# Re-staggered five-engine software pipeline: hidden-state transpose and hi/lo split moved a tile earlier, LoRA gather earlier, block-0 residual add moved to the end of the output sum

A Trainium2 kernel in raw Bass, reviewed for correctness before it was run.

## The reference

~~~python
import numpy as np
import jax
import jax.numpy as jnp
def _softmax(x, axis=-1):
    return jax.nn.softmax(x, axis=axis)
def _gelu(x):
    return jax.nn.gelu(x, approximate=True)
def _silu(x):
    return jax.nn.silu(x)
def _sigmoid(x):
    return jax.nn.sigmoid(x)
def _layernorm(x, axis=-1, eps=1e-05):
    m = jnp.mean(x, axis=axis, keepdims=True)
    v = jnp.var(x, axis=axis, keepdims=True)
    return (x - m) / jnp.sqrt(v + eps)
def _scatter_add(tgt, idx, src, axis=0):
    return tgt.at[idx].add(src)
def _segment_sum(src, seg, n):
    return jax.ops.segment_sum(src, seg, n)
kernel_name = 'mk_lm_tower_d1_tok_ids2048_r4_3f160b'
def setup_inputs(seed: int=0):
    np.random.seed(seed)
    _w = jnp.asarray
    def _rec_inputs():
        import jax
        import jax.numpy as jnp
        _rk = jax.random.key(seed)
        x = jax.random.randint(jax.random.fold_in(_rk, 1), (16, 512), 0, 31999, jnp.int32)
        return x
    x = _rec_inputs()
    def _L0_tok_setup():
        import jax, jax.numpy as jnp
        import numpy as np
        VOCAB = 8000
        D = 512
        RANK = 16
        ALPHA = 32
        SCALING = ALPHA / RANK
        BATCH, SEQ = (4, 1024)
        key = jax.random.key(seed)
        k1, k2, k3, k4 = jax.random.split(key, 4)
        x = jax.random.randint(k1, (BATCH, SEQ), 0, VOCAB, dtype=jnp.int64 if jax.config.jax_enable_x64 else jnp.int32)
        embed_weight = jax.random.normal(k2, (VOCAB, D), dtype=jnp.float32)
        lora_A = jax.random.normal(k3, (VOCAB, RANK), dtype=jnp.float32) * 0.01
        lora_B = jax.random.normal(k4, (RANK, D), dtype=jnp.float32)
        return {'x': x, 'embed_weight': embed_weight, 'lora_A': lora_A, 'lora_B': lora_B}
    _L0_tok_all = _L0_tok_setup()
    _L0_tok_in = {k: v for k, v in _L0_tok_all.items() if k in ('embed_weight', 'lora_A', 'lora_B')}
    del _L0_tok_all
    def _L0_attn_setup():
        import jax, jax.numpy as jnp
        import numpy as np
        ETA = 0.01
        ALPHA = 0.95
        THRESHOLD = 1.0
        B, S, IN, OUT = (4, 512, 512, 512)
        def _reference_tuple_inner(x, W, target_W, delta_W):
            y = jnp.einsum('bsi,oi->bso', x, W + delta_W)
            predicted = jnp.einsum('bsi,oi->bso', x, target_W)
            teach = y - predicted
            surprise = jnp.mean(jnp.linalg.norm(teach, axis=-1))
            denom = jnp.float32(B * S)
            delta = jnp.einsum('bso,bsi->oi', teach, x) / denom
            new_delta_W = jnp.where(surprise > THRESHOLD, ALPHA * delta_W + ETA * delta, delta_W)
            return (y, new_delta_W)
        key = jax.random.key(seed)
        k1, k2, k3, k4 = jax.random.split(key, 4)
        bound = 1.0 / np.sqrt(IN)
        x = jax.random.normal(k1, (B, S, IN), dtype=jnp.float32)
        W = jax.random.uniform(k2, (OUT, IN), jnp.float32, -bound, bound)
        target_W = jax.random.uniform(k3, (OUT, IN), jnp.float32, -bound, bound)
        delta_W = 0.01 * jax.random.normal(k4, (OUT, IN), dtype=jnp.float32)
        return {'x': x, 'W': W, 'target_W': target_W, 'delta_W': delta_W}
    _L0_attn_all = _L0_attn_setup()
    _L0_attn_in = {k: v for k, v in _L0_attn_all.items() if k in ('W', 'target_W', 'delta_W')}
    del _L0_attn_all
    def _L0_ffn_setup():
        import jax, jax.numpy as jnp
        import numpy as np
        BLOCK = 128
        MAXVAL = 448.0
        def _quant_dequant(x_flat):
            xb = x_flat.reshape(-1, BLOCK)
            s = jnp.max(jnp.abs(xb), axis=1, keepdims=True) / MAXVAL
            q = (xb / s).astype(jnp.float8_e4m3fn)
            return (q.astype(jnp.float32) * s).reshape(x_flat.shape)
        key = jax.random.key(seed)
        k1, k2 = jax.random.split(key)
        B, T, D, OUT = (4, 1024, 512, 512)
        x = jax.random.normal(k1, (B, T, D), dtype=jnp.float32)
        limit = float(np.sqrt(6.0 / (D + OUT)))
        weight = jax.random.uniform(k2, (OUT, D), minval=-limit, maxval=limit, dtype=jnp.float32)
        return {'x': x, 'weight': weight}
    _L0_ffn_all = _L0_ffn_setup()
    _L0_ffn_in = {k: v for k, v in _L0_ffn_all.items() if k in ('weight',)}
    del _L0_ffn_all
    return {'x': x, 'L0_tok_embed_weight': _L0_tok_in['embed_weight'], 'L0_tok_lora_A': _L0_tok_in['lora_A'], 'L0_tok_lora_B': _L0_tok_in['lora_B'], 'L0_attn_W': _L0_attn_in['W'], 'L0_attn_target_W': _L0_attn_in['target_W'], 'L0_attn_delta_W': _L0_attn_in['delta_W'], 'L0_ffn_weight': _L0_ffn_in['weight']}
def reference(x, L0_tok_embed_weight, L0_tok_lora_A, L0_tok_lora_B, L0_attn_W, L0_attn_target_W, L0_attn_delta_W, L0_ffn_weight):
    import jax
    import jax.numpy as jnp
    def _L0_tok_ref(x, embed_weight, lora_A, lora_B):
        import jax, jax.numpy as jnp
        import numpy as np
        VOCAB = 8000
        D = 512
        RANK = 16
        ALPHA = 32
        SCALING = ALPHA / RANK
        BATCH, SEQ = (4, 1024)
        base = embed_weight[x]
        lora = jnp.einsum('bsr,rd->bsd', lora_A[x], lora_B) * SCALING
        return base + lora
    def _L0_attn_ref(x, W, target_W, delta_W):
        import jax, jax.numpy as jnp
        import numpy as np
        ETA = 0.01
        ALPHA = 0.95
        THRESHOLD = 1.0
        B, S, IN, OUT = (4, 512, 512, 512)
        def _reference_tuple_inner(x, W, target_W, delta_W):
            y = jnp.einsum('bsi,oi->bso', x, W + delta_W)
            predicted = jnp.einsum('bsi,oi->bso', x, target_W)
            teach = y - predicted
            surprise = jnp.mean(jnp.linalg.norm(teach, axis=-1))
            denom = jnp.float32(B * S)
            delta = jnp.einsum('bso,bsi->oi', teach, x) / denom
            new_delta_W = jnp.where(surprise > THRESHOLD, ALPHA * delta_W + ETA * delta, delta_W)
            return (y, new_delta_W)
        return _reference_tuple_inner(x, W, target_W, delta_W)[0]
    def _L0_ffn_ref(x, weight):
        import jax, jax.numpy as jnp
        import numpy as np
        BLOCK = 128
        MAXVAL = 448.0
        def _quant_dequant(x_flat):
            xb = x_flat.reshape(-1, BLOCK)
            s = jnp.max(jnp.abs(xb), axis=1, keepdims=True) / MAXVAL
            q = (xb / s).astype(jnp.float8_e4m3fn)
            return (q.astype(jnp.float32) * s).reshape(x_flat.shape)
        B, T, D = x.shape
        x_deq = _quant_dequant(x.reshape(-1)).reshape(B * T, D)
        w_deq = _quant_dequant(weight.reshape(-1)).reshape(weight.shape)
        out = x_deq @ w_deq.T
        return out.reshape(B, T, -1)
    h = _L0_tok_ref(x, L0_tok_embed_weight, L0_tok_lora_A, L0_tok_lora_B)
    h = h + _L0_attn_ref(_layernorm(h, axis=-1), L0_attn_W, L0_attn_target_W, L0_attn_delta_W)
    h = h + _L0_ffn_ref(_layernorm(h, axis=-1), L0_ffn_weight)
    return h
_drawn_inputs = setup_inputs
def setup_inputs(seed=0):
    import zlib
    import numpy as np
    out = dict(_drawn_inputs(seed))
    spreads = {}
    factors = {}
    for name, (base, spread) in spreads.items():
        noise = np.random.default_rng([zlib.crc32(name.encode()), seed]).standard_normal(out[name].shape)
        drawn = base * np.exp(spread * noise) if base else spread * noise
        out[name] = jnp.asarray(drawn.astype(out[name].dtype))
    for name, factor in factors.items():
        out[name] = (out[name] * factor).astype(out[name].dtype)
    return out
~~~

## The kernel before

This version passed the check below.

~~~python
from contextlib import ExitStack
import concourse.bass as bass
from concourse import mybir
P = 128
ALU = mybir.AluOpType
ACT = mybir.ActivationFunctionType
AX = mybir.AxisListType
F32 = mybir.dt.float32
F32R = mybir.dt.float32r
BF16 = mybir.dt.bfloat16
I32 = mybir.dt.int32
LORA_SCALING = 2.0
EPS = 1e-5
FP8_MAX = 448.0
FP8_BITS = 4
FP8_SUBNORMAL_STEP = 2.0**-9
LIFT = 2.0 ** (24 - FP8_BITS)
RASTER_FLOOR = 1.5 * 2.0**23 * FP8_SUBNORMAL_STEP
def token_tower(
    nc: bass.Bass,
    x: bass.AP,
    embed: bass.AP,
    lora_a: bass.AP,
    lora_b: bass.AP,
    attn_w: bass.AP,
    attn_delta: bass.AP,
    ffn_w: bass.AP,
    out: bass.AP,
):
    V, D = embed.shape
    R = lora_a.shape[1]
    KC = D // P
    x_flat = x.rearrange("b s -> (b s)")
    TILES = x_flat.shape[0] // P
    PAIRS = TILES // 2
    assert 8 * R == P
    x_dram = x_flat.rearrange("(p i) -> p i", i=TILES)
    out_dram = out.rearrange("b s d -> (b s) d").rearrange("(p i) d -> p i d", i=TILES)
    with ExitStack() as ctx:
        def sb(name, shape, dt=F32):
            return ctx.enter_context(nc.sbuf_tensor(name, shape, dt))
        def psum(name):
            return ctx.enter_context(nc.psum_tensor(name, [P, D], F32))
        def sem(name):
            return ctx.enter_context(nc.semaphore(name))
        ident = sb("ident", [P, P])
        neg_ident_r = sb("neg_ident_r", [P, P], F32R)
        ident_b = sb("ident_b", [P, P], BF16)
        neg_ident_b = sb("neg_ident_b", [P, P], BF16)
        minus_half = sb("minus_half", [P, 1])
        ones = sb("ones", [P, 2 * 2 * R])
        ids_raw = sb("ids_raw", [P, TILES], I32)
        ids_wrap = sb("ids_wrap", [P, TILES])
        ids_sum = sb("ids_sum", [P, TILES])
        ids = sb("ids", [P, TILES], I32)
        lora_b8 = sb("lora_b8", [P, D])
        lora_bh = sb("lora_bh", [P, D], F32R)
        lora_bs = sb("lora_bs", [P, D], F32R)
        wa_in = sb("wa_in", [P, KC, D])
        wd_in = sb("wd_in", [P, KC, D])
        wa_sum = sb("wa_sum", [P, KC])
        wf_in = sb("wf_in", [P, KC, D])
        wf_max = sb("wf_max", [P, KC * KC])
        wf_scale = sb("wf_scale", [P, KC * KC])
        wf_inv = sb("wf_inv", [P, KC * KC])
        wf_v = sb("wf_v", [P, KC, D])
        wf_abs = sb("wf_abs", [P, KC, D], BF16)
        wf_raster = sb("wf_raster", [P, KC, D], BF16)
        wf_t = sb("wf_t", [P, KC, D])
        wf_q = sb("wf_q", [P, KC, D])
        wf_deq = sb("wf_deq", [P, KC, D])
        wa_hi = sb("wa_hi", [P, KC, D], F32R)
        wa_lo = sb("wa_lo", [P, KC, D], F32R)
        wf_hi = sb("wf_hi", [P, KC, D], F32R)
        wf_lo = sb("wf_lo", [P, KC, D], F32R)
        ids_base = sb("ids_base", [P, 2], I32)
        ids_lora = sb("ids_lora", [P, 2], I32)
        base = [sb(f"base{u}", [P, D]) for u in range(2)]
        a_rows = sb("a_rows", [P, 2, R])
        a_split = sb("a_split", [P, 2, 4, R], F32R)
        a_t = sb("a_t", [P, P], F32R)
        h0 = [sb(f"h0_{u}", [P, D]) for u in range(2)]
        sum0 = [sb(f"sum0_{u}", [P, 1]) for u in range(2)]
        ssq0 = [sb(f"ssq0_{u}", [P, 1]) for u in range(2)]
        var0 = [sb(f"var0_{u}", [P, 1]) for u in range(2)]
        rstd0 = [sb(f"rstd0_{u}", [P, 1]) for u in range(2)]
        hi_t = [sb(f"hi_t{u}", [P, KC, P], F32R) for u in range(2)]
        lo_t = [sb(f"lo_t{u}", [P, KC, P], F32R) for u in range(2)]
        h1 = [sb(f"h1_{u}", [P, D]) for u in range(2)]
        sum1 = [sb(f"sum1_{u}", [P, 1]) for u in range(2)]
        cen = sb("cen", [P, D])
        ssq1 = [sb(f"ssq1_{u}", [P, 1]) for u in range(2)]
        var1 = [sb(f"var1_{u}", [P, 1]) for u in range(2)]
        rstd1 = [sb(f"rstd1_{u}", [P, 1]) for u in range(2)]
        bmax = [sb(f"bmax{u}", [P, KC]) for u in range(2)]
        binv = sb("binv", [P, KC])
        v = sb("v", [P, D])
        v_abs = sb("v_abs", [P, D], BF16)
        raster = sb("raster", [P, D], BF16)
        bscale = [sb(f"bscale{u}", [P, KC]) for u in range(2)]
        q_t = sb("q_t", [P, KC, P], F32R)
        part0 = sb("part0", [P, D])
        acc0 = sb("acc0", [P, D])
        outb = [sb(f"outb{u}", [P, D]) for u in range(2)]
        junk = sb("junk", [P, D], BF16)
        junk1 = sb("junk1", [P, D], BF16)
        lora_ps = psum("lora_ps")
        ht_ps = psum("ht_ps")
        y_ps = psum("y_ps")
        qt_ps = psum("qt_ps")
        ffn_ps = [psum(f"ffn_ps{b}") for b in range(KC)]
        banks = [lora_ps, ht_ps, y_ps, qt_ps, *ffn_ps]
        ids_landed, attn_landed, ffn_landed, lorab_landed = map(
            sem, ("ids_landed", "attn_landed", "ffn_landed", "lorab_landed"))
        zeroed, neg_ready, consts_ready, ids_step, ids_ready = map(
            sem, ("zeroed", "neg_ready", "consts_ready", "ids_step", "ids_ready"))
        lorab_hi, lorab_ready = map(sem, ("lorab_hi", "lorab_ready"))
        wa_step, wa_centred, wf_step, wf_abs_ready, wf_deq_ready = map(
            sem, ("wa_step", "wa_centred", "wf_step", "wf_abs_ready", "wf_deq_ready"))
        w_turned, w_hi_ready, w_lo_ready = map(sem, ("w_turned", "w_hi_ready", "w_lo_ready"))
        base_landed = [sem(f"base_landed{u}") for u in range(2)]
        a_landed = sem("a_landed")
        ids_set, ids_lora_set = sem("ids_set"), sem("ids_lora_set")
        a_hi_ready, a_split_ready = sem("a_hi_ready"), sem("a_split_ready")
        at_turned, at_ready = sem("at_turned"), sem("at_ready")
        lora_ready, h0_ready, ssq0_ready, var0_ready, rstd0_ready = map(
            sem, ("lora_ready", "h0_ready", "ssq0_ready", "var0_ready", "rstd0_ready"))
        ht_ready, hi_ready, rest_ready, lo_ready, y_ready = map(
            sem, ("ht_ready", "hi_ready", "rest_ready", "lo_ready", "y_ready"))
        h1_ready, cen_ready, ssq1_ready, var1_ready, rstd1_ready = map(
            sem, ("h1_ready", "cen_ready", "ssq1_ready", "var1_ready", "rstd1_ready"))
        bmax_ready, binv_ready, v_ready, v_abs_ready, raster_ready, bscale_ready = map(
            sem, ("bmax_ready", "binv_ready", "v_ready", "v_abs_ready", "raster_ready", "bscale_ready"))
        qt_turned, qt_ready = sem("qt_turned"), sem("qt_ready")
        ffn_ready = [sem(f"ffn_ready{b}") for b in range(KC)]
        part0_ready, acc_ready = sem("part0_ready"), sem("acc_ready")
        added = [acc_ready] + [sem(f"added{b}") for b in range(1, KC)]
        out_ready = added[-1]
        stored = [sem(f"stored{u}") for u in range(2)]
        def tile(k, u, d=0):
            return k + (u + d) // 2, (u + d) % 2
        def exists(k, u):
            return not isinstance(k, int) or 0 <= 2 * k + u < TILES
        def wait(eng, s, value):
            if not isinstance(value, int) or value > 0:
                eng.wait_ge(s, value)
        FIRST, LAST = -4, TILES
        LOOP = (1, PAIRS - 2)
        def steps(eng, step, before=None):
            for i in range(FIRST, 2 * LOOP[0]):
                if before:
                    before(i)
                step(i // 2, i % 2)
            with eng.Fori(*LOOP) as k:
                step(k, 0)
                step(k, 1)
            for i in range(2 * LOOP[1], LAST + 1):
                step(i // 2, i % 2)
        block = ctx.enter_context(nc.Block())
        @block.sync
        def _(sp):
            sp.dma_start(ids_raw[:], x_dram).then_inc(ids_landed, 16)
            for g in range(P // R):
                sp.dma_start(lora_b8[g * R:(g + 1) * R, :], lora_b).then_inc(lorab_landed, 16)
            sp.dma_start(wa_in[:], attn_w.rearrange("(c p) k -> p c k", p=P)).then_inc(attn_landed, 16)
            sp.dma_start(wd_in[:], attn_delta.rearrange("(c p) k -> p c k", p=P)).then_inc(attn_landed, 16)
            sp.dma_start(wf_in[:], ffn_w.rearrange("(c p) k -> p c k", p=P)).then_inc(ffn_landed, 16)
            def step(k, u):
                k, u = tile(k, u, -1)
                if exists(k, u):
                    wait(sp, out_ready, 2 * k + u + 1)
                    sp.dma_start(out_dram[:, bass.ds(2 * k + u, 1), :], outb[u][:].unsqueeze(1))\
                      .then_inc(stored[u], 16)
            steps(sp, step)
            for u in range(2):
                sp.wait_ge(stored[u], 16 * PAIRS)
        @block.gpsimd
        def _(pool):
            n = 0
            for t, fill in ((ident, 1.0), (ident_b, 1.0), (neg_ident_b, -1.0)):
                n += 1
                pool.memset(t[:], 0.0).then_inc(zeroed, 1)
                pool.wait_ge(zeroed, n)
                if t is ident:
                    pool.affine_select(out=neg_ident_r[:], in_=ident[:], compare_op=ALU.not_equal, fill=-1.0, base=0,
                                       pattern=[[-1, P]], channel_multiplier=1).then_inc(neg_ready, 1)
                    pool.wait_ge(neg_ready, 1)
                pool.affine_select(out=t[:], in_=t[:], compare_op=ALU.not_equal, fill=fill, base=0,
                                   pattern=[[-1, P]], channel_multiplier=1).then_inc(consts_ready, 1)
            pool.memset(minus_half[:], -0.5).then_inc(consts_ready, 1)
            pool.memset(ones[:], 1.0).then_inc(consts_ready, 1)
            pool.wait_ge(consts_ready, 5)
            pool.wait_ge(ids_ready, 1)
            def step(k, u):
                kn, un = tile(k, u, 1)
                if exists(kn, un):
                    wait(pool, var0_ready, 2 * kn + un + 1)
                    wait(pool, h1_ready, 2 * kn + un - 1)
                    pool.tensor_tensor(rstd0[un][:], var0[un][:], minus_half[:], ALU.pow).then_inc(rstd0_ready, 1)
                kg, ug = tile(k, u, 3)
                if exists(kg, ug):
                    pool.tensor_copy(ids_base[:, ug:ug + 1], ids[:, bass.ds(2 * kg + ug, 1)]).then_inc(ids_set, 1)
                lora_pair = u == 0 and exists(k + 2, 0)
                if lora_pair:
                    pool.tensor_copy(ids_lora[:], ids[:, bass.ds(2 * k + 4, 2)]).then_inc(ids_lora_set, 1)
                kp, up = tile(k, u, -1)
                if exists(kg, ug):
                    wait(pool, ids_set, 2 * kg + ug + 1)
                if lora_pair:
                    wait(pool, ids_lora_set, k + 3)
                if exists(kp, up):
                    wait(pool, bscale_ready, 2 * kp + up - 1)
                    wait(pool, var1_ready, 2 * kp + up + 1)
                    pool.tensor_tensor(rstd1[up][:], var1[up][:], minus_half[:], ALU.pow).then_inc(rstd1_ready, 1)
                if exists(kg, ug):
                    pool.indirect_dma_start(base[ug][:], None, embed,
                                            bass.IndirectOffsetOnAxis(ap=ids_base[:, ug:ug + 1], axis=0))\
                        .then_inc(base_landed[ug], 16)
                if lora_pair:
                    for t in range(2):
                        pool.indirect_dma_start(a_rows[:, t, :], None, lora_a,
                                                bass.IndirectOffsetOnAxis(ap=ids_lora[:, t:t + 1], axis=0))\
                            .then_inc(a_landed, 16)
                if exists(kp, up):
                    wait(pool, part0_ready, 2 * kp + up + 1)
                    wait(pool, added[1], 2 * kp + up)
                    pool.tensor_tensor(acc0[:], h1[up][:], part0[:], ALU.add).then_inc(added[0], 1)
                q = k + 2
                if u == 1 and exists(q, 0):
                    wait(pool, a_landed, 32 * q + 32)
                    wait(pool, at_turned, q)
                    rows = a_rows[:].unsqueeze(2)
                    pool.tensor_tensor(a_split[:, :, 0:1, :], rows, ones4.unsqueeze(2), ALU.mult).then_inc(a_hi_ready, 1)
                    wait(pool, a_hi_ready, q + 1)
                    pool.tensor_tensor(a_split[:, :, 1:2, :], rows, a_split[:, :, 0:1, :].bitcast(F32),
                                       ALU.subtract)
                    pool.tensor_tensor(a_split[:, :, 3:4, :], rows, a_split[:, :, 0:1, :].bitcast(F32),
                                       ALU.subtract)
                    pool.tensor_tensor(a_split[:, :, 2:3, :], rows, ones4.unsqueeze(2), ALU.mult)\
                        .then_inc(a_split_ready, 1)
            ones4 = ones[:, 0:2 * R].rearrange("p (t r) -> p t r", t=2)
            steps(pool, step)
        @block.scalar
        def _(act):
            def hi_of_weight(n, hi, c):
                act.wait_ge(w_turned, n + 1)
                act.activation(hi[:, c, :], banks[n][:], ACT.Copy, scale=1.0 / D if n < KC else 1.0)\
                   .then_inc(w_hi_ready, 1)
            for c in range(KC):
                hi_of_weight(c, wa_hi, c)
            def step(k, u):
                kn, un = tile(k, u, 1)
                kp, up = tile(k, u, -1)
                if exists(kn, un):
                    t = 2 * kn + un
                    wait(act, y_ready, t - 1)
                    wait(act, ht_ready, t + 1)
                    act.activation(hi_t[un][:].rearrange("p c t -> p (c t)"), ht_ps[:], ACT.Copy)\
                       .then_inc(hi_ready, 1)
                if exists(kp, up):
                    t = 2 * kp + up
                    wait(act, raster_ready, t)
                    wait(act, v_ready, t + 1)
                    act.activation(v_abs[:], v[:], ACT.Abs, scale=LIFT).then_inc(v_abs_ready, 1)
                    wait(act, var1_ready, t - 1)
                    wait(act, cen_ready, t + 1)
                    act.activation(junk1[:], cen[:], ACT.Square, accum_out=ssq1[up][:]).then_inc(ssq1_ready, 1)
                if u == 0 and exists(k + 1, 0):
                    wait(act, lora_ready, 2 * (k + 1))
                    wait(act, at_turned, k + 2)
                    act.activation(a_t[:], lora_ps[:, 0:P], ACT.Copy).then_inc(at_ready, 1)
                if exists(kn, un):
                    t = 2 * kn + un
                    wait(act, var0_ready, t - 1)
                    wait(act, h0_ready, t + 1)
                    act.activation(junk[:], h0[un][:], ACT.Square, bias=sum0[un][:], scale=-float(D),
                                   accum_out=ssq0[un][:]).then_inc(ssq0_ready, 1)
                if exists(kp, up):
                    t = 2 * kp + up
                    wait(act, ffn_ready[KC - 1], t)
                    wait(act, qt_turned, t + 1)
                    act.activation(q_t[:].rearrange("p c t -> p (c t)"), qt_ps[:], ACT.Copy).then_inc(qt_ready, 1)
                if exists(kn, un):
                    t = 2 * kn + un
                    wait(act, rest_ready, t + 1)
                    act.activation(lo_t[un][:].rearrange("p c t -> p (c t)"), ht_ps[:], ACT.Copy)\
                       .then_inc(lo_ready, 1)
                if exists(kp, up):
                    t = 2 * kp + up
                    wait(act, added[0], t)
                    wait(act, bscale_ready, t + 1)
                    wait(act, ffn_ready[0], t + 1)
                    act.activation(part0[:], ffn_ps[0][:], ACT.Copy, scale=bscale[up][:, 0:1])\
                       .then_inc(part0_ready, 1)
            def before(i):
                if i == 0:
                    act.wait_ge(wf_step, 3)
                    act.activation(wf_abs[:], wf_v[:], ACT.Abs, scale=LIFT).then_inc(wf_abs_ready, 1)
                    for c in range(KC):
                        hi_of_weight(KC + c, wf_hi, c)
            steps(act, step, before)
        @block.tensor
        def _(pe):
            pe.wait_ge(consts_ready, 5)
            def turn_weight(ready, w, first):
                pe.wait_ge(ready, 1)
                for c in range(KC):
                    for o in range(KC):
                        last = pe.transpose(banks[first + c][:, o * P:(o + 1) * P], w[:, o, c * P:(c + 1) * P], ident[:])
                    last.then_inc(w_turned, 1)
            turn_weight(wa_centred, wa_in, 0)
            def step(k, u):
                kn, un = tile(k, u, 1)
                kp, up = tile(k, u, -1)
                kl, ul = tile(k, u, 2)
                if exists(kn, un):
                    t = 2 * kn + un
                    wait(pe, lo_ready, t)
                    wait(pe, h0_ready, t + 1)
                    for c in range(KC):
                        last = pe.matmul(ht_ps[:, c * P:(c + 1) * P], h0[un][:, c * P:(c + 1) * P], ident[:],
                                         is_transpose=True, start=(c == 0), stop=False, skip_group_check=True)
                    last.then_inc(ht_ready, 1)
                if u == 0 and exists(k + 1, 0):
                    wait(pe, h0_ready, 2 * (k + 1))
                    wait(pe, a_split_ready, k + 2)
                    pe.transpose(lora_ps[:, 0:P], a_split[:].bitcast(F32).rearrange("p t s r -> p (t s r)"), ident[:])\
                      .then_inc(at_turned, 1)
                if exists(k, u):
                    wait(pe, h1_ready, 2 * k + u)
                    wait(pe, hi_ready, 2 * k + u + 1)
                    for c in range(KC):
                        pe.matmul(y_ps[:], hi_t[u][:, c, :], wa_hi[:, c, :], start=(c == 0), stop=False)
                        pe.matmul(y_ps[:], hi_t[u][:, c, :], wa_lo[:, c, :], start=False, stop=False)
                if exists(kp, up):
                    t = 2 * kp + up
                    wait(pe, qt_ready, t)
                    wait(pe, v_ready, t + 1)
                    wait(pe, raster_ready, t + 1)
                    for c in range(KC):
                        cs = slice(c * P, (c + 1) * P)
                        pe.matmul(qt_ps[:, cs], raster[:, cs], neg_ident_b[:], start=True, stop=False)
                        pe.matmul(qt_ps[:, cs], v[:, cs], ident[:], is_transpose=True, start=False, stop=False)
                        last = pe.matmul(qt_ps[:, cs], raster[:, cs], ident_b[:], start=False, stop=True)
                    last.then_inc(qt_turned, 1)
                if exists(kn, un):
                    wait(pe, hi_ready, 2 * kn + un + 1)
                    pe.matmul(ht_ps[:], neg_ident_r[:], hi_t[un][:].rearrange("p c t -> p (c t)"),
                              start=False, stop=True, skip_group_check=True).then_inc(rest_ready, 1)
                if exists(k, u):
                    wait(pe, lo_ready, 2 * k + u + 1)
                    for c in range(KC):
                        last = pe.matmul(y_ps[:], lo_t[u][:, c, :], wa_hi[:, c, :], start=False, stop=(c == KC - 1))
                    last.then_inc(y_ready, 1)
                if exists(kl, ul):
                    wait(pe, h0_ready, 2 * kl + ul)
                    wait(pe, at_ready, kl + 1)
                    rows = slice(ul * 4 * R, (ul + 1) * 4 * R)
                    pe.matmul(lora_ps[:], a_t[rows, :], lora_bs[rows, :], start=True, stop=True)\
                      .then_inc(lora_ready, 1)
                if exists(kp, up):
                    t = 2 * kp + up
                    for b in range(KC):
                        if b == 0:
                            wait(pe, part0_ready, t)
                            wait(pe, qt_ready, t + 1)
                        else:
                            wait(pe, added[b], t)
                        pe.matmul(ffn_ps[b][:], q_t[:, b, :], wf_hi[:, b, :], start=True, stop=False)
                        pe.matmul(ffn_ps[b][:], q_t[:, b, :], wf_lo[:, b, :], start=False, stop=True)\
                          .then_inc(ffn_ready[b], 1)
            def before(i):
                if i == FIRST:
                    pe.wait_ge(w_lo_ready, KC)
                    pe.wait_ge(lorab_ready, 1)
                if i == 0:
                    turn_weight(wf_deq_ready, wf_deq, KC)
                if i == 1:
                    pe.wait_ge(w_lo_ready, 2 * KC)
            steps(pe, step, before)
        @block.vector
        def _(dve):
            dve.wait_ge(ids_landed, 16)
            dve.tensor_scalar(ids_wrap[:], ids_raw[:], 0.0, float(V), ALU.is_lt, ALU.mult).then_inc(ids_step, 1)
            dve.wait_ge(ids_step, 1)
            dve.tensor_tensor(ids_sum[:], ids_raw[:], ids_wrap[:], ALU.add).then_inc(ids_step, 1)
            dve.wait_ge(ids_step, 2)
            dve.tensor_scalar(ids[:], ids_sum[:], float(V - 1), 0.0, ALU.min, ALU.max).then_inc(ids_ready, 1)
            dve.wait_ge(lorab_landed, 16 * (P // R))
            dve.tensor_scalar(lora_bh[:], lora_b8[:], LORA_SCALING, None, ALU.mult).then_inc(lorab_hi, 1)
            dve.wait_ge(lorab_hi, 1)
            for g in range(4):
                rows = slice(32 * g, 32 * (g + 1))
                if g % 2 == 0:
                    last = dve.tensor_copy(lora_bs[rows, :], lora_bh[rows, :].bitcast(F32))
                else:
                    last = dve.scalar_tensor_tensor(out=lora_bs[rows, :], in0=lora_b8[rows, :], scalar=LORA_SCALING,
                                                    in1=lora_bh[rows, :].bitcast(F32), op0=ALU.mult,
                                                    op1=ALU.subtract)
            last.then_inc(lorab_ready, 1)
            dve.wait_ge(attn_landed, 32)
            dve.tensor_tensor(wd_in[:], wa_in[:], wd_in[:], ALU.add).then_inc(wa_step, 1)
            dve.wait_ge(wa_step, 1)
            dve.tensor_reduce(wa_sum[:], wd_in[:], AX.X, ALU.add).then_inc(wa_step, 1)
            dve.wait_ge(wa_step, 2)
            for c in range(KC):
                last = dve.tensor_scalar(wa_in[:, c, :], wd_in[:, c, :], float(D), wa_sum[:, c:c + 1],
                                         ALU.mult, ALU.subtract)
            last.then_inc(wa_centred, 1)
            def lo_of_weight(n, hi, lo, c):
                dve.wait_ge(w_hi_ready, n + 1)
                dve.scalar_tensor_tensor(out=lo[:, c, :], in0=banks[n][:], scalar=1.0 / D if n < KC else 1.0,
                                         in1=hi[:, c, :].bitcast(F32), op0=ALU.mult, op1=ALU.subtract)\
                   .then_inc(w_lo_ready, 1)
            for c in range(KC):
                lo_of_weight(c, wa_hi, wa_lo, c)
            def blocks(t):
                return t.rearrange("p c (b k) -> p (c b) k", k=P)
            def ffn_weight():
                done = 0
                def then(ins):
                    nonlocal done
                    done += 1
                    ins.then_inc(wf_step, 1)
                    dve.wait_ge(wf_step, done)
                def spread(t):
                    return t[:].unsqueeze(2).to_broadcast([P, KC * KC, P])
                dve.wait_ge(ffn_landed, 16)
                then(dve.tensor_reduce(wf_max[:], blocks(wf_in[:]), AX.X, ALU.max, apply_absolute_value=True))
                dve.tensor_scalar(wf_scale[:], wf_max[:], 1.0 / FP8_MAX, None, ALU.mult)
                then(dve.reciprocal(wf_inv[:], wf_max[:]))
                then(dve.scalar_tensor_tensor(out=blocks(wf_v[:]), in0=blocks(wf_in[:]), scalar=FP8_MAX,
                                              in1=spread(wf_inv), op0=ALU.mult, op1=ALU.mult))
                dve.wait_ge(wf_abs_ready, 1)
                then(dve.tensor_scalar(wf_raster[:], wf_abs[:], RASTER_FLOOR, None, ALU.max))
                then(dve.tensor_tensor(wf_t[:], wf_raster[:], wf_v[:], ALU.subtract))
                then(dve.tensor_tensor(wf_q[:], wf_raster[:], wf_t[:], ALU.subtract))
                dve.tensor_tensor(blocks(wf_deq[:]), blocks(wf_q[:]), spread(wf_scale), ALU.mult)\
                   .then_inc(wf_deq_ready, 1)
                for c in range(KC):
                    lo_of_weight(KC + c, wf_hi, wf_lo, c)
            def before(i):
                if i == 0:
                    ffn_weight()
            def step(k, u):
                kn, un = tile(k, u, 1)
                kp, up = tile(k, u, -1)
                kl, ul = tile(k, u, 2)
                if exists(kp, up):
                    t = 2 * kp + up
                    wait(dve, rstd1_ready, t - 1)
                    wait(dve, ssq1_ready, t + 1)
                    dve.tensor_scalar(var1[up][:], ssq1[up][:], float(D) ** -3, EPS, ALU.mult, ALU.add)\
                       .then_inc(var1_ready, 1)
                if exists(kn, un):
                    t = 2 * kn + un
                    wait(dve, rstd0_ready, t - 1)
                    wait(dve, ssq0_ready, t + 1)
                    dve.tensor_scalar(var0[un][:], ssq0[un][:], float(D) ** -3, EPS, ALU.mult, ALU.add)\
                       .then_inc(var0_ready, 1)
                if exists(k, u):
                    t = 2 * k + u
                    wait(dve, added[0], t - 1)
                    wait(dve, cen_ready, t - 1)
                    wait(dve, rstd0_ready, t + 1)
                    wait(dve, y_ready, t + 1)
                    dve.scalar_tensor_tensor(out=h1[u][:], in0=y_ps[:], scalar=rstd0[u][:], in1=h0[u][:],
                                             op0=ALU.mult, op1=ALU.add, accum_out=sum1[u][:]).then_inc(h1_ready, 1)
                if exists(kl, ul):
                    t = 2 * kl + ul
                    wait(dve, ht_ready, t - 1)
                    wait(dve, h1_ready, t - 1)
                    wait(dve, base_landed[ul], 16 * (kl + 1))
                    wait(dve, lora_ready, t + 1)
                    dve.scalar_tensor_tensor(out=h0[ul][:], in0=lora_ps[:], scalar=1.0, in1=base[ul][:],
                                             op0=ALU.mult, op1=ALU.add, accum_out=sum0[ul][:]).then_inc(h0_ready, 1)
                if exists(kp, up):
                    t = 2 * kp + up
                    wait(dve, added[KC - 1], t - 1)
                    wait(dve, rstd1_ready, t + 1)
                    dve.tensor_scalar(bscale[up][:], bmax[up][:], rstd1[up][:], 1.0 / (FP8_MAX * D),
                                      ALU.mult, ALU.mult).then_inc(bscale_ready, 1)
                if exists(k, u):
                    t = 2 * k + u
                    wait(dve, ssq1_ready, t)
                    wait(dve, v_ready, t)
                    wait(dve, h1_ready, t + 1)
                    dve.tensor_scalar(cen[:], h1[u][:], float(D), sum1[u][:], ALU.mult, ALU.subtract)\
                       .then_inc(cen_ready, 1)
                    wait(dve, bscale_ready, t - 1)
                    wait(dve, cen_ready, t + 1)
                    dve.tensor_reduce(bmax[u][:], cen[:].rearrange("p (b k) -> p b k", k=P), AX.X, ALU.max,
                                      apply_absolute_value=True).then_inc(bmax_ready, 1)
                    wait(dve, bmax_ready, t + 1)
                    dve.reciprocal(binv[:], bmax[u][:]).then_inc(binv_ready, 1)
                    wait(dve, qt_turned, t)
                    wait(dve, v_abs_ready, t)
                    wait(dve, binv_ready, t + 1)
                    dve.scalar_tensor_tensor(out=v[:].rearrange("p (b k) -> p b k", k=P),
                                             in0=cen[:].rearrange("p (b k) -> p b k", k=P), scalar=FP8_MAX,
                                             in1=binv[:].unsqueeze(2).to_broadcast([P, KC, P]),
                                             op0=ALU.mult, op1=ALU.mult).then_inc(v_ready, 1)
                def add_block(b):
                    t = 2 * kp + up
                    if b == 1:
                        wait(dve, stored[up], 16 * kp)
                    wait(dve, added[b - 1], t + 1)
                    wait(dve, ffn_ready[b], t + 1)
                    dve.scalar_tensor_tensor(out=outb[up][:], in0=ffn_ps[b][:], scalar=bscale[up][:, b:b + 1],
                                             in1=acc0[:] if b == 1 else outb[up][:], op0=ALU.mult, op1=ALU.add)\
                       .then_inc(added[b], 1)
                if exists(kp, up):
                    add_block(1)
                if exists(k, u):
                    t = 2 * k + u
                    wait(dve, v_abs_ready, t + 1)
                    dve.tensor_scalar(raster[:], v_abs[:], RASTER_FLOOR, None, ALU.max).then_inc(raster_ready, 1)
                if exists(kp, up):
                    for b in range(2, KC):
                        add_block(b)
            steps(dve, step, before)
_INS = ["x", "L0_tok_embed_weight", "L0_tok_lora_A", "L0_tok_lora_B", "L0_attn_W", "L0_attn_delta_W", "L0_ffn_weight"]
_OUT = "out"
def kernel(**inputs):
    import numpy as _np
    import concourse.bacc as _bacc
    from concourse import mybir as _mybir
    from concourse.bass_utils import run_bass_kernel_spmd as _run
    nc = _bacc.Bacc("TRN2", target_bir_lowering=False, num_devices=1)
    arrays, args = {}, []
    for name in _INS:
        a = _np.ascontiguousarray(inputs[name])
        arrays[f"in_{name}_dram"] = a
        args.append(nc.dram_tensor(f"in_{name}_dram", a.shape, _mybir.dt.from_np(a.dtype), kind="ExternalInput").ap())
    shape = (*inputs["x"].shape, inputs["L0_tok_embed_weight"].shape[1])
    out = nc.dram_tensor(_OUT, shape, _mybir.dt.float32, kind="ExternalOutput").ap()
    token_tower(nc, *args, out)
    r = _run(nc, [arrays], core_ids=[0])
    return r.results[0][_OUT]
~~~

## The change

The change re-times the hand-synchronised pipeline so that each engine finds its inputs ready sooner. The transpose and high-part copy of `h0` now run two tiles ahead, which lets all twelve attention matmuls of a tile issue as one run, and the LoRA row gather and split move half a pair earlier. On VectorE, `h0` of the tile two ahead is formed before `h1` of the current tile. The buffer `acc0` is dropped: the block sums start from `h1`, and GpSimd adds `part0` in place as the last step before the store.

~~~diff
--- before.py
+++ after.py
@@ -99,9 +99,8 @@
         raster = sb("raster", [P, D], BF16)
         bscale = [sb(f"bscale{u}", [P, KC]) for u in range(2)]
         q_t = sb("q_t", [P, KC, P], F32R)
         part0 = sb("part0", [P, D])
-        acc0 = sb("acc0", [P, D])
         outb = [sb(f"outb{u}", [P, D]) for u in range(2)]
         junk = sb("junk", [P, D], BF16)
         junk1 = sb("junk1", [P, D], BF16)
         lora_ps = psum("lora_ps")
@@ -132,21 +131,20 @@
         bmax_ready, binv_ready, v_ready, v_abs_ready, raster_ready, bscale_ready = map(
             sem, ("bmax_ready", "binv_ready", "v_ready", "v_abs_ready", "raster_ready", "bscale_ready"))
         qt_turned, qt_ready = sem("qt_turned"), sem("qt_ready")
         ffn_ready = [sem(f"ffn_ready{b}") for b in range(KC)]
-        part0_ready, acc_ready = sem("part0_ready"), sem("acc_ready")
-        added = [acc_ready] + [sem(f"added{b}") for b in range(1, KC)]
-        out_ready = added[-1]
+        part0_ready, out_ready = sem("part0_ready"), sem("out_ready")
+        added = [None] + [sem(f"added{b}") for b in range(1, KC)]
         stored = [sem(f"stored{u}") for u in range(2)]
         def tile(k, u, d=0):
             return k + (u + d) // 2, (u + d) % 2
         def exists(k, u):
             return not isinstance(k, int) or 0 <= 2 * k + u < TILES
         def wait(eng, s, value):
             if not isinstance(value, int) or value > 0:
                 eng.wait_ge(s, value)
-        FIRST, LAST = -4, TILES
-        LOOP = (1, PAIRS - 2)
+        FIRST, LAST = -5, TILES
+        LOOP = (1, PAIRS - 3)
         def steps(eng, step, before=None):
             for i in range(FIRST, 2 * LOOP[0]):
                 if before:
                     before(i)
@@ -192,53 +190,54 @@
             pool.wait_ge(consts_ready, 5)
             pool.wait_ge(ids_ready, 1)
             def step(k, u):
                 kn, un = tile(k, u, 1)
-                if exists(kn, un):
-                    wait(pool, var0_ready, 2 * kn + un + 1)
-                    wait(pool, h1_ready, 2 * kn + un - 1)
-                    pool.tensor_tensor(rstd0[un][:], var0[un][:], minus_half[:], ALU.pow).then_inc(rstd0_ready, 1)
+                kp, up = tile(k, u, -1)
                 kg, ug = tile(k, u, 3)
+                gather_pair = u == 1 and exists(k + 3, 0)
+                split_pair = u == 0 and exists(k + 2, 0)
                 if exists(kg, ug):
                     pool.tensor_copy(ids_base[:, ug:ug + 1], ids[:, bass.ds(2 * kg + ug, 1)]).then_inc(ids_set, 1)
-                lora_pair = u == 0 and exists(k + 2, 0)
-                if lora_pair:
-                    pool.tensor_copy(ids_lora[:], ids[:, bass.ds(2 * k + 4, 2)]).then_inc(ids_lora_set, 1)
-                kp, up = tile(k, u, -1)
-                if exists(kg, ug):
-                    wait(pool, ids_set, 2 * kg + ug + 1)
-                if lora_pair:
-                    wait(pool, ids_lora_set, k + 3)
+                if gather_pair:
+                    pool.tensor_copy(ids_lora[:], ids[:, bass.ds(2 * k + 6, 2)]).then_inc(ids_lora_set, 1)
                 if exists(kp, up):
                     wait(pool, bscale_ready, 2 * kp + up - 1)
                     wait(pool, var1_ready, 2 * kp + up + 1)
                     pool.tensor_tensor(rstd1[up][:], var1[up][:], minus_half[:], ALU.pow).then_inc(rstd1_ready, 1)
                 if exists(kg, ug):
+                    wait(pool, ids_set, 2 * kg + ug + 1)
+                if gather_pair:
+                    wait(pool, ids_lora_set, k + 4)
+                if exists(kn, un):
+                    wait(pool, h1_ready, 2 * kn + un - 1)
+                    wait(pool, var0_ready, 2 * kn + un + 1)
+                    pool.tensor_tensor(rstd0[un][:], var0[un][:], minus_half[:], ALU.pow).then_inc(rstd0_ready, 1)
+                if exists(kg, ug):
                     pool.indirect_dma_start(base[ug][:], None, embed,
                                             bass.IndirectOffsetOnAxis(ap=ids_base[:, ug:ug + 1], axis=0))\
                         .then_inc(base_landed[ug], 16)
-                if lora_pair:
+                if gather_pair:
                     for t in range(2):
                         pool.indirect_dma_start(a_rows[:, t, :], None, lora_a,
                                                 bass.IndirectOffsetOnAxis(ap=ids_lora[:, t:t + 1], axis=0))\
                             .then_inc(a_landed, 16)
-                if exists(kp, up):
-                    wait(pool, part0_ready, 2 * kp + up + 1)
-                    wait(pool, added[1], 2 * kp + up)
-                    pool.tensor_tensor(acc0[:], h1[up][:], part0[:], ALU.add).then_inc(added[0], 1)
-                q = k + 2
-                if u == 1 and exists(q, 0):
+                if split_pair:
+                    q = k + 2
                     wait(pool, a_landed, 32 * q + 32)
                     wait(pool, at_turned, q)
                     rows = a_rows[:].unsqueeze(2)
                     pool.tensor_tensor(a_split[:, :, 0:1, :], rows, ones4.unsqueeze(2), ALU.mult).then_inc(a_hi_ready, 1)
                     wait(pool, a_hi_ready, q + 1)
-                    pool.tensor_tensor(a_split[:, :, 1:2, :], rows, a_split[:, :, 0:1, :].bitcast(F32),
-                                       ALU.subtract)
-                    pool.tensor_tensor(a_split[:, :, 3:4, :], rows, a_split[:, :, 0:1, :].bitcast(F32),
-                                       ALU.subtract)
+                    for c in (1, 3):
+                        pool.tensor_tensor(a_split[:, :, c:c + 1, :], rows, a_split[:, :, 0:1, :].bitcast(F32),
+                                           ALU.subtract)
                     pool.tensor_tensor(a_split[:, :, 2:3, :], rows, ones4.unsqueeze(2), ALU.mult)\
                         .then_inc(a_split_ready, 1)
+                if exists(kp, up):
+                    t = 2 * kp + up
+                    wait(pool, part0_ready, t + 1)
+                    wait(pool, added[KC - 1], t + 1)
+                    pool.tensor_tensor(outb[up][:], outb[up][:], part0[:], ALU.add).then_inc(out_ready, 1)
             ones4 = ones[:, 0:2 * R].rearrange("p (t r) -> p t r", t=2)
             steps(pool, step)
         @block.scalar
         def _(act):
@@ -250,49 +249,51 @@
                 hi_of_weight(c, wa_hi, c)
             def step(k, u):
                 kn, un = tile(k, u, 1)
                 kp, up = tile(k, u, -1)
+                kl, ul = tile(k, u, 2)
                 if exists(kn, un):
                     t = 2 * kn + un
                     wait(act, y_ready, t - 1)
+                    wait(act, rest_ready, t + 1)
+                    act.activation(lo_t[un][:].rearrange("p c t -> p (c t)"), ht_ps[:], ACT.Copy)\
+                       .then_inc(lo_ready, 1)
+                if exists(kl, ul):
+                    t = 2 * kl + ul
+                    wait(act, var0_ready, t - 1)
+                    wait(act, h0_ready, t + 1)
+                    act.activation(junk[:], h0[ul][:], ACT.Square, bias=sum0[ul][:], scale=-float(D),
+                                   accum_out=ssq0[ul][:]).then_inc(ssq0_ready, 1)
+                if exists(kp, up):
+                    t = 2 * kp + up
+                    wait(act, ffn_ready[KC - 1], t)
+                    wait(act, qt_turned, t + 1)
+                    act.activation(q_t[:].rearrange("p c t -> p (c t)"), qt_ps[:], ACT.Copy).then_inc(qt_ready, 1)
+                if exists(kl, ul):
+                    t = 2 * kl + ul
+                    wait(act, y_ready, t - 1)
                     wait(act, ht_ready, t + 1)
-                    act.activation(hi_t[un][:].rearrange("p c t -> p (c t)"), ht_ps[:], ACT.Copy)\
+                    act.activation(hi_t[ul][:].rearrange("p c t -> p (c t)"), ht_ps[:], ACT.Copy)\
                        .then_inc(hi_ready, 1)
-                if exists(kp, up):
-                    t = 2 * kp + up
+                if u == 1 and exists(k + 2, 0):
+                    wait(act, lora_ready, 2 * (k + 2))
+                    wait(act, at_turned, k + 3)
+                    act.activation(a_t[:], lora_ps[:, 0:P], ACT.Copy).then_inc(at_ready, 1)
+                if exists(kp, up):
+                    t = 2 * kp + up
+                    wait(act, out_ready, t)
+                    wait(act, bscale_ready, t + 1)
+                    wait(act, ffn_ready[0], t + 1)
+                    act.activation(part0[:], ffn_ps[0][:], ACT.Copy, scale=bscale[up][:, 0:1])\
+                       .then_inc(part0_ready, 1)
+                if exists(k, u):
+                    t = 2 * k + u
                     wait(act, raster_ready, t)
                     wait(act, v_ready, t + 1)
                     act.activation(v_abs[:], v[:], ACT.Abs, scale=LIFT).then_inc(v_abs_ready, 1)
                     wait(act, var1_ready, t - 1)
                     wait(act, cen_ready, t + 1)
-                    act.activation(junk1[:], cen[:], ACT.Square, accum_out=ssq1[up][:]).then_inc(ssq1_ready, 1)
-                if u == 0 and exists(k + 1, 0):
-                    wait(act, lora_ready, 2 * (k + 1))
-                    wait(act, at_turned, k + 2)
-                    act.activation(a_t[:], lora_ps[:, 0:P], ACT.Copy).then_inc(at_ready, 1)
-                if exists(kn, un):
-                    t = 2 * kn + un
-                    wait(act, var0_ready, t - 1)
-                    wait(act, h0_ready, t + 1)
-                    act.activation(junk[:], h0[un][:], ACT.Square, bias=sum0[un][:], scale=-float(D),
-                                   accum_out=ssq0[un][:]).then_inc(ssq0_ready, 1)
-                if exists(kp, up):
-                    t = 2 * kp + up
-                    wait(act, ffn_ready[KC - 1], t)
-                    wait(act, qt_turned, t + 1)
-                    act.activation(q_t[:].rearrange("p c t -> p (c t)"), qt_ps[:], ACT.Copy).then_inc(qt_ready, 1)
-                if exists(kn, un):
-                    t = 2 * kn + un
-                    wait(act, rest_ready, t + 1)
-                    act.activation(lo_t[un][:].rearrange("p c t -> p (c t)"), ht_ps[:], ACT.Copy)\
-                       .then_inc(lo_ready, 1)
-                if exists(kp, up):
-                    t = 2 * kp + up
-                    wait(act, added[0], t)
-                    wait(act, bscale_ready, t + 1)
-                    wait(act, ffn_ready[0], t + 1)
-                    act.activation(part0[:], ffn_ps[0][:], ACT.Copy, scale=bscale[up][:, 0:1])\
-                       .then_inc(part0_ready, 1)
+                    act.activation(junk1[:], cen[:], ACT.Square, accum_out=ssq1[u][:]).then_inc(ssq1_ready, 1)
             def before(i):
                 if i == 0:
                     act.wait_ge(wf_step, 3)
                     act.activation(wf_abs[:], wf_v[:], ACT.Abs, scale=LIFT).then_inc(wf_abs_ready, 1)
@@ -312,27 +313,26 @@
             def step(k, u):
                 kn, un = tile(k, u, 1)
                 kp, up = tile(k, u, -1)
                 kl, ul = tile(k, u, 2)
+                if exists(kl, ul):
+                    wait(pe, h0_ready, 2 * kl + ul)
+                    wait(pe, at_ready, kl + 1)
+                    rows = slice(ul * 4 * R, (ul + 1) * 4 * R)
+                    pe.matmul(lora_ps[:], a_t[rows, :], lora_bs[rows, :], start=True, stop=True)\
+                      .then_inc(lora_ready, 1)
                 if exists(kn, un):
-                    t = 2 * kn + un
-                    wait(pe, lo_ready, t)
-                    wait(pe, h0_ready, t + 1)
-                    for c in range(KC):
-                        last = pe.matmul(ht_ps[:, c * P:(c + 1) * P], h0[un][:, c * P:(c + 1) * P], ident[:],
-                                         is_transpose=True, start=(c == 0), stop=False, skip_group_check=True)
-                    last.then_inc(ht_ready, 1)
-                if u == 0 and exists(k + 1, 0):
-                    wait(pe, h0_ready, 2 * (k + 1))
-                    wait(pe, a_split_ready, k + 2)
-                    pe.transpose(lora_ps[:, 0:P], a_split[:].bitcast(F32).rearrange("p t s r -> p (t s r)"), ident[:])\
-                      .then_inc(at_turned, 1)
+                    wait(pe, hi_ready, 2 * kn + un + 1)
+                    pe.matmul(ht_ps[:], neg_ident_r[:], hi_t[un][:].rearrange("p c t -> p (c t)"),
+                              start=False, stop=True, skip_group_check=True).then_inc(rest_ready, 1)
                 if exists(k, u):
                     wait(pe, h1_ready, 2 * k + u)
-                    wait(pe, hi_ready, 2 * k + u + 1)
+                    wait(pe, lo_ready, 2 * k + u + 1)
                     for c in range(KC):
                         pe.matmul(y_ps[:], hi_t[u][:, c, :], wa_hi[:, c, :], start=(c == 0), stop=False)
                         pe.matmul(y_ps[:], hi_t[u][:, c, :], wa_lo[:, c, :], start=False, stop=False)
+                        last = pe.matmul(y_ps[:], lo_t[u][:, c, :], wa_hi[:, c, :], start=False, stop=(c == KC - 1))
+                    last.then_inc(y_ready, 1)
                 if exists(kp, up):
                     t = 2 * kp + up
                     wait(pe, qt_ready, t)
                     wait(pe, v_ready, t + 1)
@@ -342,23 +342,21 @@
                         pe.matmul(qt_ps[:, cs], raster[:, cs], neg_ident_b[:], start=True, stop=False)
                         pe.matmul(qt_ps[:, cs], v[:, cs], ident[:], is_transpose=True, start=False, stop=False)
                         last = pe.matmul(qt_ps[:, cs], raster[:, cs], ident_b[:], start=False, stop=True)
                     last.then_inc(qt_turned, 1)
-                if exists(kn, un):
-                    wait(pe, hi_ready, 2 * kn + un + 1)
-                    pe.matmul(ht_ps[:], neg_ident_r[:], hi_t[un][:].rearrange("p c t -> p (c t)"),
-                              start=False, stop=True, skip_group_check=True).then_inc(rest_ready, 1)
-                if exists(k, u):
-                    wait(pe, lo_ready, 2 * k + u + 1)
+                if exists(kl, ul):
+                    t = 2 * kl + ul
+                    wait(pe, lo_ready, t)
+                    wait(pe, h0_ready, t + 1)
                     for c in range(KC):
-                        last = pe.matmul(y_ps[:], lo_t[u][:, c, :], wa_hi[:, c, :], start=False, stop=(c == KC - 1))
-                    last.then_inc(y_ready, 1)
-                if exists(kl, ul):
-                    wait(pe, h0_ready, 2 * kl + ul)
-                    wait(pe, at_ready, kl + 1)
-                    rows = slice(ul * 4 * R, (ul + 1) * 4 * R)
-                    pe.matmul(lora_ps[:], a_t[rows, :], lora_bs[rows, :], start=True, stop=True)\
-                      .then_inc(lora_ready, 1)
+                        last = pe.matmul(ht_ps[:, c * P:(c + 1) * P], h0[ul][:, c * P:(c + 1) * P], ident[:],
+                                         is_transpose=True, start=(c == 0), stop=False, skip_group_check=True)
+                    last.then_inc(ht_ready, 1)
+                if u == 1 and exists(k + 2, 0):
+                    wait(pe, h0_ready, 2 * (k + 2))
+                    wait(pe, a_split_ready, k + 3)
+                    pe.transpose(lora_ps[:, 0:P], a_split[:].bitcast(F32).rearrange("p t s r -> p (t s r)"), ident[:])\
+                      .then_inc(at_turned, 1)
                 if exists(kp, up):
                     t = 2 * kp + up
                     for b in range(KC):
                         if b == 0:
@@ -457,27 +455,28 @@
                     wait(dve, rstd0_ready, t - 1)
                     wait(dve, ssq0_ready, t + 1)
                     dve.tensor_scalar(var0[un][:], ssq0[un][:], float(D) ** -3, EPS, ALU.mult, ALU.add)\
                        .then_inc(var0_ready, 1)
-                if exists(k, u):
-                    t = 2 * k + u
-                    wait(dve, added[0], t - 1)
-                    wait(dve, cen_ready, t - 1)
-                    wait(dve, rstd0_ready, t + 1)
-                    wait(dve, y_ready, t + 1)
-                    dve.scalar_tensor_tensor(out=h1[u][:], in0=y_ps[:], scalar=rstd0[u][:], in1=h0[u][:],
-                                             op0=ALU.mult, op1=ALU.add, accum_out=sum1[u][:]).then_inc(h1_ready, 1)
                 if exists(kl, ul):
                     t = 2 * kl + ul
                     wait(dve, ht_ready, t - 1)
                     wait(dve, h1_ready, t - 1)
                     wait(dve, base_landed[ul], 16 * (kl + 1))
                     wait(dve, lora_ready, t + 1)
                     dve.scalar_tensor_tensor(out=h0[ul][:], in0=lora_ps[:], scalar=1.0, in1=base[ul][:],
                                              op0=ALU.mult, op1=ALU.add, accum_out=sum0[ul][:]).then_inc(h0_ready, 1)
+                if exists(k, u):
+                    t = 2 * k + u
+                    wait(dve, added[1], t - 1)
+                    wait(dve, cen_ready, t - 1)
+                    wait(dve, rstd0_ready, t + 1)
+                    wait(dve, y_ready, t + 1)
+                    dve.scalar_tensor_tensor(out=h1[u][:], in0=y_ps[:], scalar=rstd0[u][:], in1=h0[u][:],
+                                             op0=ALU.mult, op1=ALU.add, accum_out=sum1[u][:]).then_inc(h1_ready, 1)
                 if exists(kp, up):
                     t = 2 * kp + up
                     wait(dve, added[KC - 1], t - 1)
+                    wait(dve, part0_ready, t - 1)
                     wait(dve, rstd1_ready, t + 1)
                     dve.tensor_scalar(bscale[up][:], bmax[up][:], rstd1[up][:], 1.0 / (FP8_MAX * D),
                                       ALU.mult, ALU.mult).then_inc(bscale_ready, 1)
                 if exists(k, u):
@@ -503,12 +502,13 @@
                 def add_block(b):
                     t = 2 * kp + up
                     if b == 1:
                         wait(dve, stored[up], 16 * kp)
-                    wait(dve, added[b - 1], t + 1)
+                    else:
+                        wait(dve, added[b - 1], t + 1)
                     wait(dve, ffn_ready[b], t + 1)
                     dve.scalar_tensor_tensor(out=outb[up][:], in0=ffn_ps[b][:], scalar=bscale[up][:, b:b + 1],
-                                             in1=acc0[:] if b == 1 else outb[up][:], op0=ALU.mult, op1=ALU.add)\
+                                             in1=h1[up][:] if b == 1 else outb[up][:], op0=ALU.mult, op1=ALU.add)\
                        .then_inc(added[b], 1)
                 if exists(kp, up):
                     add_block(1)
                 if exists(k, u):
~~~

## The check

The check is the build for the chip, then a run in the instruction-level simulator with its race detector on. The run must end, and the outputs must be finite and agree with the reference within bounds. The ways it can end:

A. it passes
B. a data race: two accesses to the same memory (SBUF, PSUM or DRAM) that nothing orders, a PSUM bank conflict among them
C. a semaphore race: a wait that different increments can meet, or an increment or clear that is not ordered with a wait and can change what the wait sees
D. deadlock or hang: instructions wait on each other for ever, whether the build finds the cycle, the simulator stops, or the run times out
E. NaN or inf turns up in an output or on the way
F. wrong values: finite, but they differ from the reference by more than the check allows
G. a read of memory that was never written or still holds another tile's data, or an access out of bounds
H. the build refuses the kernel: no space, an operand or instruction that the hardware rules do not allow, or a check of the builder such as low-precision accumulation
I. the chip stops the program with an error

## The review, before the run

Write i = 2k+u for the step. TILES = 64 and PAIRS = 32, so steps run from -5 to 64. The loop body covers k = 1..28, with the remaining steps unrolled.

**VectorE order of `h0` and `h1` (least trusted).** `kl, ul = tile(k, u, 2)` is unchanged, so step i forms `h0` of tile i+2.
- That block still carries `wait(dve, h1_ready, t - 1)` with t = i+2, so it needs `h1_ready` ≥ i+1, meaning `h1` of tiles 0..i is finished.
- The only increment of `h1_ready` is VectorE's own `h1` instruction. The change moves that block from before the `h0` block to after it.
- At i = -2 and i = -1 the wait values are -1 and 0, so `wait` emits nothing.
- At i = 0, t = 2 and VectorE waits for `h1_ready` ≥ 1. The instruction that would raise it from 0 is the next block of the same in-order stream.

The wait itself is not superfluous. `h0` has two buffers, and tile i+2 lands in `h0[u]`, which `h1` of tile i still reads as `in1=h0[u][:]`. Deleting the wait would replace the hang with a lost residual. The new order needs a third `h0` buffer, or `h1` placed first again.

**Does the program reach that step?**
- LoRA pair 0 is gathered at Pool step -5 and split at -4. PE turns it and ACT copies it to `a_t` at -3, and `lora_ready` reaches 1 at PE step -2.
- VectorE forms `h0(0)` at -2 and `h0(1)` at -1. ACT makes `hi(0)` at -2 and `lo(0)` at -1. PE's `rest(0)` at -1 has `hi_ready` ≥ 1.
- `ffn_weight()` at i = 0 needs `wf_abs_ready`, which ACT gives in its own `before(0)` after step -1. Nothing there waits on VectorE step 0.
- In VectorE step 0, `var0(1)` needs `ssq0_ready` ≥ 2, supplied by ACT step -1. The next instruction is the `h0(2)` block, which blocks.
- The others then stop: ACT step 0 at `h0_ready` ≥ 3, PE step 0 at the `h0` transpose, Pool step 1 at `var1_ready` ≥ 1, SP at `out_ready` ≥ 1.

**`ids_base` reuse (second suspicion).** Pool now copies ids for tile i+3 before its `var0_ready` wait; previously that wait came first and proved the gather of tile i+1 had landed.
- From i = 2 on, the previous step's wait on `added[KC - 1]` covers it.
- At i = 0, column 1 is rewritten while only `var0(0)` is known, so nothing proves that the tile 1 gather finished.
- This is a race only if the index read counts as part of the asynchronous transfer rather than of Pool's descriptor generation. If it does, it would be reported before the hang.

**Checked and found safe.**
- `ids_lora`: the split at (k,0) waits `a_landed` ≥ 32(k+2)+32 before the rewrite at (k,1).
- `a_rows`: the split is followed by a later Pool copy and its `ids_set` wait before the next gather, as before.
- `a_split`: rewritten only after `at_turned` ≥ q.
- `lora_ps`: the transpose waits `h0_ready`, and the matmul waits `at_ready` ≥ kl+1.
- `ht_ps`: `ht(t)` waits `lo_ready` ≥ t, and `rest` waits `hi_ready`. The accumulation bits are cleared by the first transpose, with `start=(c == 0)`, and each transpose sets them on its own columns.
- `hi_t` and `lo_t`: ACT waits `y_ready` ≥ t-1 before overwriting either.
- `outb`: `add_block(1)` waits `stored`, Pool waits `added[KC - 1]`, and SP waits `out_ready`.
- `part0`: ACT waits `out_ready` ≥ t.
- `bscale`: the added `part0_ready` wait covers ACT's read.
- `h1`: `added[1]` ≥ t-1 covers its new reader.
- Loop bounds: k = 28 gathers pair 31, the last one.
- Numerics: only the order of additions changes, in the final sum and in the accumulation into `y_ps`.

Chances: A 1%, B 9%, C 1%, D 86%, E 0.5%, F 1%, G 0.5%, H 0.5%, I 0.5%.

Forecast: D

## The result

The version failed with a data race.

~~~text
RaceCondition: Single-core race (core 0)
WRITE(ids_base) without proper synchronization with prior op READ(ids_base) that updates base_landed1 to 16, but this WRITE only waited on base_landed1 >= 0.
Prior Instruction I-169 :  PL DMACopy out=[dt.float32@base1_set:[[512, 128], [1, 512]]] in=[dt.float32@in_L0_tok_embed_weight_dram_set:[[512, 8000], [1, 512]], dt.int32@ids_base_set+1:[[2, 128], [1, 1]], R[Pool_last_index_167]] queue=qPoolDynamic mode=Copy oob_is_err=True cce_op=AluOpType.bypass single_packet=False ant_dge_precooked=False  update:S[base_landed1]+=16
Current Instruction I-192 :  PL TensorCopy out=[dt.int32@ids_base_set+1:[[2, 128], [1, 1]]] in=[dt.int32@ids_set+3:[[64, 128], [1, 1]]]  update:S[ids_set]++1
~~~

## Why

**The fault.** On GpSimd the change moves the copy that refills a column of `ids_base` to the front of the step, ahead of the wait that had protected it. The line is `pool.tensor_copy(ids_base[:, ug:ug + 1], ids[:, bass.ds(2 * kg + ug, 1)])`. Write i = 2k+u; the step handles tile i+3 in column (i+3) % 2, the column last used by tile i+1.

In the old code the step opened with `wait(pool, var0_ready, 2 * kn + un + 1)` for tile i+1. On VectorE, `var0` of that tile follows its `h0`, which waits `base_landed[ul]`. So the old wait proved that the gather of tile i+1 had finished with this column. In the new code the same wait comes after the copy.

**How the message comes about.**
- I-169 takes `base_landed1` to 16, so it is the first gather into `base1`: tile 1, issued at i = -2.
- I-192 reads `ids_set+3` and writes `ids_base_set+1`: tile 3, column 1, at i = 0.
- The newest `var0_ready` wait behind I-192 is that of step -1, for tile 0 (value 1). On VectorE, `var0` of tile 0 comes in step -1 before `h0` of tile 1, so it proves only `base_landed0`.
- GpSimd's waits on `added[KC - 1]` begin at step 1. The wait on `a_landed` in step -2 covers row gathers issued in step -3, before I-169. The next one, in step 0, comes after the copy.
- Nothing therefore carries `base_landed1` to GpSimd, and the tool says `this WRITE only waited on base_landed1 >= 0`.

From i = 2 on, the previous step's `wait(pool, added[KC - 1], t + 1)` covers the copy: VectorE adds the blocks of tile i-2 in step i-1, after `h0` of tile i+1. The hole is in the prologue's last steps.

**Repair (not run).** No repair is shown. The smallest for this message is `wait(pool, base_landed[ug], 16 * kg)` directly before the copy. It emits nothing for tiles 0 and 1 and asks for 16 at tile 3. The awaited gather was issued earlier by GpSimd itself and depends on no later step, so this wait adds no cycle. Moving the `var0_ready` wait back in front of the copy would serve too. Both are a real ordering, not a silencing of the check.

**A second fault, not run.** On VectorE, the `h0` block of step i now stands before the `h1` block of step i and still holds `wait(dve, h1_ready, t - 1)`. At i = 0, t = 2 and it asks for 1. The only increment of `h1_ready` is the later `h1` instruction of the same stream. By the code VectorE waits for ever, so the race repair alone should not pass. Putting `h1` first again, as before the change, removes that cycle.

The removal of `acc0`, the new `out_ready`, the loop bounds and the moved matmuls have no part in the message.

**Not settled.** By the same reasoning, the copies at i = -1 (tile 2, column 0) and i = 1 (tile 4, column 0) also lost their `var0_ready` wait, yet the one at i = -1, which comes before I-192, was not reported. In step -2 GpSimd waited for `a_landed` ≥ 64, whose last 32 come from row gathers issued after tile 0's gather on the same Pool queue; the wait for 96 in step 0 stands in the same place for the copy at i = 1. The checker may count that as ordering; nothing shown confirms it. No run shows the program beyond the first race, so neither the hang nor the numerics is confirmed.

## On a chip

The checker counts the index read as lasting until `base_landed1` rises; whether the chip still reads the indices that late is not stated by anything shown. The Trainium skill's page "GPSIMD Engine Reference" says Q7 cores generate the descriptors, and the code has a wait on `a_hi_ready` between this gather and the copy, so harm is uncertain here; a late index read would fetch rows of the wrong tile. Apart from the race, the code's `h1_ready` order would hang VectorE on a chip as well.

## The review in hindsight

The review named the cause but chose another letter. Its second suspicion gives the buffer, the column, the step and the missing proof: "At i = 0, column 1 is rewritten while only `var0(0)` is known". It also said such a race "would be reported before the hang".

The step that went wrong is "This is a race only if the index read counts as part of the asynchronous transfer". That condition was left open and weighed at 9%, though the forecast turned on it. Code gave a hint: the accepted version rewrote each column only behind a wait that implied that very gather's completion, at every step from the prologue on. `ids_base` is an operand of an instruction that signals completion through `base_landed`, so reading it as in use until that signal was the safe assumption.

The list of steps was also short. The copies at i = -1 and i = 1 lost their `var0_ready` wait too, and the review does not mention them.

The hang it forecast follows from the code: at i = 0 the wait for `h1_ready` ≥ 1 precedes the only instruction that raises it. The run stopped at the race, so that was not tested.

## What to carry to other kernels

When a wait is moved in a hand-synchronised stream, list every buffer it protected through other engines, not only the operand of the instruction beside it. Treat the index operand of an indirect DMA as in use until the DMA's completion semaphore has been waited for, directly or through a chain. Count the prologue steps one by one, because a wait that covers the steady state may not exist yet in the first trips. When two faults are found, ask which one the run meets first.
